# Reordering of the Vector engine's per-trip work in the graph-attention software pipeline

A Trainium2 kernel in raw Bass, reviewed for correctness before it was run.

## The reference

~~~python
import numpy as np
import jax
import jax.numpy as jnp
def _softmax(x, axis=-1):
    return jax.nn.softmax(x, axis=axis)
def _gelu(x):
    return jax.nn.gelu(x, approximate=True)
def _silu(x):
    return jax.nn.silu(x)
def _sigmoid(x):
    return jax.nn.sigmoid(x)
def _layernorm(x, axis=-1, eps=1e-05):
    m = jnp.mean(x, axis=axis, keepdims=True)
    v = jnp.var(x, axis=axis, keepdims=True)
    return (x - m) / jnp.sqrt(v + eps)
def _scatter_add(tgt, idx, src, axis=0):
    return tgt.at[idx].add(src)
def _segment_sum(src, seg, n):
    return jax.ops.segment_sum(src, seg, n)
kernel_name = 'mk_adj_ffn_d2_adj_r2_209344'
def setup_inputs(seed: int=0):
    np.random.seed(seed)
    _w = jnp.asarray
    def _rec_inputs():
        import jax
        import jax.numpy as jnp
        _gk = jax.random.key(seed)
        x = -0.0002928 + 1 * jax.random.normal(jax.random.fold_in(_gk, 1), (32, 256, 128), jnp.float32)
        _w = (1.0 + jnp.arange(256, dtype=jnp.float32)) ** (-0.5)
        _w = _w / _w.mean()
        _pij = jnp.clip(0.0078125 * _w[:, None] * _w[None, :], 0.0, 1.0)
        _a = jax.random.uniform(jax.random.fold_in(_gk, 2), (256, 256)) < _pij
        adj = _a.astype(jnp.int32)
        return (x, adj)
    x, adj = _rec_inputs()
    def _L0_gnn_setup():
        import jax, jax.numpy as jnp
        import numpy as np
        LEAKY_ALPHA = 0.2
        key = jax.random.key(seed)
        k1, k2, k3, k4 = jax.random.split(key, 4)
        B, N, Fin, Fout = (8, 1024, 128, 128)
        h = jax.random.normal(k1, (B, N, Fin), dtype=jnp.float32)
        adj = jax.random.randint(k2, (N, N), 0, 2, dtype=jnp.int32)
        W = jax.random.normal(k3, (Fin, Fout), dtype=jnp.float32) * (1.414 * (6.0 / (Fin + Fout)) ** 0.5)
        a = jax.random.normal(k4, (2 * Fout, 1), dtype=jnp.float32) * (1.414 * (6.0 / (2 * Fout + 1)) ** 0.5)
        return {'h': h, 'adj': adj, 'W': W, 'a': a}
    _L0_gnn_all = _L0_gnn_setup()
    _L0_gnn_in = {k: v for k, v in _L0_gnn_all.items() if k in ('W', 'a')}
    del _L0_gnn_all
    def _L0_ffn_setup():
        import jax, jax.numpy as jnp
        import numpy as np
        C = 128
        EPS = 1e-05
        N_ITERS = 30
        def _layernorm(x, w, bias):
            mu = jnp.mean(x, axis=-1, keepdims=True)
            var = jnp.mean(jnp.square(x - mu), axis=-1, keepdims=True)
            return (x - mu) * jax.lax.rsqrt(var + EPS) * w + bias
        key = jax.random.key(seed)
        kx, kw, kb, klw, klb = jax.random.split(key, 5)
        x = jax.random.normal(kx, (8, 1024, C), dtype=jnp.float32)
        bound = 1.0 / np.sqrt(C)
        W = jax.random.uniform(kw, (C, C), minval=-bound, maxval=bound, dtype=jnp.float32)
        b = jax.random.uniform(kb, (C,), minval=-bound, maxval=bound, dtype=jnp.float32)
        ln_w = jnp.ones((C,), dtype=jnp.float32)
        ln_b = jnp.zeros((C,), dtype=jnp.float32)
        return {'x': x, 'ln_w': ln_w, 'ln_b': ln_b, 'W': W, 'b': b}
    _L0_ffn_all = _L0_ffn_setup()
    _L0_ffn_in = {k: v for k, v in _L0_ffn_all.items() if k in ('ln_w', 'ln_b', 'W', 'b')}
    del _L0_ffn_all
    def _L1_gnn_setup():
        import jax, jax.numpy as jnp
        import numpy as np
        NEG_BIG = -9000000000000000.0
        key = jax.random.key(seed)
        k1, k2, k3, k4 = jax.random.split(key, 4)
        bs, N, Fin, Fout = (8, 1024, 128, 128)
        x = jax.random.normal(k1, (bs, N, Fin), dtype=jnp.float32)
        adj = jax.random.randint(k2, (N, N), 0, 2, dtype=jnp.int32)
        W = jax.random.normal(k3, (Fin, Fout), dtype=jnp.float32) * (1.414 / np.sqrt(Fin))
        a = jax.random.normal(k4, (2 * Fout, 1), dtype=jnp.float32) * 0.1
        return {'x': x, 'adj': adj, 'W': W, 'a': a}
    _L1_gnn_all = _L1_gnn_setup()
    _L1_gnn_in = {k: v for k, v in _L1_gnn_all.items() if k in ('W', 'a')}
    del _L1_gnn_all
    def _L1_ffn_setup():
        import jax, jax.numpy as jnp
        import numpy as np
        B, S, D, F, E, K = (8, 1024, 128, 512, 8, 2)
        key = jax.random.key(seed)
        ks = jax.random.split(key, 10)
        s = 0.02
        return {'x': jax.random.normal(ks[0], (B, S, D), dtype=jnp.float32), 'Wr': jax.random.normal(ks[1], (D, E), dtype=jnp.float32) * s, 'W1s': jax.random.normal(ks[2], (D, F), dtype=jnp.float32) * s, 'b1s': jnp.zeros((F,), dtype=jnp.float32), 'W2s': jax.random.normal(ks[3], (F, D), dtype=jnp.float32) * s, 'b2s': jnp.zeros((D,), dtype=jnp.float32), 'W1p': jax.random.normal(ks[4], (E, D, F), dtype=jnp.float32) * s, 'b1p': jnp.zeros((E, F), dtype=jnp.float32), 'W2p': jax.random.normal(ks[5], (E, F, D), dtype=jnp.float32) * s, 'b2p': jnp.zeros((E, D), dtype=jnp.float32)}
    _L1_ffn_all = _L1_ffn_setup()
    _L1_ffn_in = {k: v for k, v in _L1_ffn_all.items() if k in ('Wr', 'W1s', 'b1s', 'W2s', 'b2s', 'W1p', 'b1p', 'W2p', 'b2p')}
    del _L1_ffn_all
    return {'x': x, 'adj': adj, 'L0_gnn_W': _L0_gnn_in['W'], 'L0_gnn_a': _L0_gnn_in['a'], 'L0_ffn_ln_w': _L0_ffn_in['ln_w'], 'L0_ffn_ln_b': _L0_ffn_in['ln_b'], 'L0_ffn_W': _L0_ffn_in['W'], 'L0_ffn_b': _L0_ffn_in['b'], 'L1_gnn_W': _L1_gnn_in['W'], 'L1_gnn_a': _L1_gnn_in['a'], 'L1_ffn_Wr': _L1_ffn_in['Wr'], 'L1_ffn_W1s': _L1_ffn_in['W1s'], 'L1_ffn_b1s': _L1_ffn_in['b1s'], 'L1_ffn_W2s': _L1_ffn_in['W2s'], 'L1_ffn_b2s': _L1_ffn_in['b2s'], 'L1_ffn_W1p': _L1_ffn_in['W1p'], 'L1_ffn_b1p': _L1_ffn_in['b1p'], 'L1_ffn_W2p': _L1_ffn_in['W2p'], 'L1_ffn_b2p': _L1_ffn_in['b2p']}
def reference(x, adj, L0_gnn_W, L0_gnn_a, L0_ffn_ln_w, L0_ffn_ln_b, L0_ffn_W, L0_ffn_b, L1_gnn_W, L1_gnn_a, L1_ffn_Wr, L1_ffn_W1s, L1_ffn_b1s, L1_ffn_W2s, L1_ffn_b2s, L1_ffn_W1p, L1_ffn_b1p, L1_ffn_W2p, L1_ffn_b2p):
    import jax
    import jax.numpy as jnp
    def _L0_gnn_ref(h, adj, W, a):
        import jax, jax.numpy as jnp
        import numpy as np
        LEAKY_ALPHA = 0.2
        Fout = W.shape[1]
        Wh = jnp.einsum('bnf,fo->bno', h, W)
        a1 = a[:Fout, 0]
        a2 = a[Fout:, 0]
        s_i = Wh @ a1
        s_j = Wh @ a2
        e = jax.nn.leaky_relu(s_i[:, :, None] + s_j[:, None, :], negative_slope=LEAKY_ALPHA)
        N = Wh.shape[1]
        mask = (adj > 0) | jnp.eye(N, dtype=bool)
        e = jnp.where(mask[None, :, :], e, -jnp.inf)
        attention = jax.nn.softmax(e, axis=-1)
        attention = jnp.nan_to_num(attention, nan=0.0)
        h_prime = jnp.einsum('bij,bjo->bio', attention, Wh)
        return jax.nn.elu(h_prime)
    def _L0_ffn_ref(x, ln_w, ln_b, W, b):
        import jax, jax.numpy as jnp
        import numpy as np
        C = 128
        EPS = 1e-05
        N_ITERS = 30
        def _layernorm(x, w, bias):
            mu = jnp.mean(x, axis=-1, keepdims=True)
            var = jnp.mean(jnp.square(x - mu), axis=-1, keepdims=True)
            return (x - mu) * jax.lax.rsqrt(var + EPS) * w + bias
        def step(h, _):
            h = h + 0.01 * jnp.tanh(h)
            h = h * jax.nn.sigmoid(h)
            h = _layernorm(h, ln_w, ln_b)
            h = jnp.einsum('bsc,dc->bsd', h, W) + b
            return (h, None)
        x, _ = jax.lax.scan(step, x, None, length=N_ITERS)
        return x
    def _L1_gnn_ref(x, adj, W, a):
        import jax, jax.numpy as jnp
        import numpy as np
        NEG_BIG = -9000000000000000.0
        alpha = 0.2
        h = jnp.matmul(x, W)
        Fout = h.shape[-1]
        a1, a2 = (a[:Fout, 0], a[Fout:, 0])
        s1 = jnp.einsum('bnf,f->bn', h, a1)
        s2 = jnp.einsum('bnf,f->bn', h, a2)
        e = jax.nn.leaky_relu(s1[:, :, None] + s2[:, None, :], negative_slope=alpha)
        attention = jnp.where(adj[None, :, :] > 0, e, NEG_BIG)
        attention = jax.nn.softmax(attention, axis=-1)
        h_prime = jnp.matmul(attention, h)
        return jax.nn.elu(h_prime)
    def _L1_ffn_ref(x, Wr, W1s, b1s, W2s, b2s, W1p, b1p, W2p, b2p):
        import jax, jax.numpy as jnp
        import numpy as np
        B, S, D, F, E, K = (8, 1024, 128, 512, 8, 2)
        gelu = lambda t: jax.nn.gelu(t, approximate=False)
        shared = gelu(x @ W1s + b1s) @ W2s + b2s
        rw = jax.nn.softmax(x @ Wr, axis=-1)
        topw, topi = jax.lax.top_k(rw, K)
        topw = topw / jnp.sum(topw, axis=-1, keepdims=True)
        mask = jnp.sum(jax.nn.one_hot(topi, E, dtype=topw.dtype) * topw[..., None], axis=-2)
        h = gelu(jnp.einsum('bsd,edf->bsef', x, W1p) + b1p)
        priv = jnp.einsum('bsef,efd->bsed', h, W2p) + b2p
        routed = jnp.einsum('bsed,bse->bsd', priv, mask)
        return shared + routed
    x = x + _L0_gnn_ref(_layernorm(x, axis=-1), adj, L0_gnn_W, L0_gnn_a)
    x = x + _L0_ffn_ref(_layernorm(x, axis=-1), L0_ffn_ln_w, L0_ffn_ln_b, L0_ffn_W, L0_ffn_b)
    x = x + _L1_gnn_ref(_layernorm(x, axis=-1), adj, L1_gnn_W, L1_gnn_a)
    x = x + _L1_ffn_ref(_layernorm(x, axis=-1), L1_ffn_Wr, L1_ffn_W1s, L1_ffn_b1s, L1_ffn_W2s, L1_ffn_b2s, L1_ffn_W1p, L1_ffn_b1p, L1_ffn_W2p, L1_ffn_b2p)
    return x
_drawn_inputs = setup_inputs
def setup_inputs(seed=0):
    import zlib
    import numpy as np
    out = dict(_drawn_inputs(seed))
    spreads = {'L0_ffn_ln_w': (1.0, 0.2),
     'L0_ffn_ln_b': (0.0, 0.1),
     'L1_ffn_b1s': (0.0, 0.8),
     'L1_ffn_b2s': (0.0, 0.1),
     'L1_ffn_b1p': (0.0, 0.8),
     'L1_ffn_b2p': (0.0, 0.268)}
    factors = {'L1_ffn_W1p': 3.5, 'L1_ffn_W2p': 3.157}
    for name, (base, spread) in spreads.items():
        noise = np.random.default_rng([zlib.crc32(name.encode()), seed]).standard_normal(out[name].shape)
        drawn = base * np.exp(spread * noise) if base else spread * noise
        out[name] = jnp.asarray(drawn.astype(out[name].dtype))
    for name, factor in factors.items():
        out[name] = (out[name] * factor).astype(out[name].dtype)
    return out
~~~

## The kernel before

This version passed the check below.

Parts that the change does not touch are left out, as marked.

~~~python
from contextlib import ExitStack
import concourse.bass as bass
from concourse import mybir
ACT = mybir.ActivationFunctionType
ALU = mybir.AluOpType
AX = mybir.AxisListType
F32 = mybir.dt.float32
BF16 = mybir.dt.bfloat16
I32 = mybir.dt.int32
P = 128
C = 128
B, N = 32, 256
HB = N // P
T = B * HB
EPS = 1e-5
BIG = 2.0 ** 100
ALPHA = 0.2
ITERS = 30
GT4 = 4
G = T // GT4
SETS = G // 4
HS = 100.0
E, F = 8, 512
FC = F // P
ES = E + 1
PARTS = 2
TP = T // PARTS
R = 256
RS = R // P
CR = C + 2
NCH = 2 * TP * P // R + E - 1
GP = G // PARTS
class Item:
    def __init__(self, i, slot):
        self.i, self.slot = i, slot
    def first(self, n):
        return isinstance(self.i, int) and self.i < n
def build_program(nc, x, adj, gW0, ga0, lnw, lnb, fW, fb, gW1, ga1, Wr, W1s, b1s, W2s, b2s, W1p, b1p, W2p, b2p, out):
    with ExitStack() as ctx:
        def sb(name, shape, dt=F32):
            return ctx.enter_context(nc.sbuf_tensor(name, shape, dt))
        def sem(name):
            return ctx.enter_context(nc.semaphore(name))
        ps = ctx.enter_context(nc.psum_tensor("ps", [P, 8, 512], F32))
        X = sb("X", [P, T * C])
        ident = sb("ident", [P, P])
        ones = sb("ones", [P, P])
        half = sb("half", [P, T])
        cap = sb("cap", [P, 2, HB, N])
        adj_i = sb("adj_i", [P, HB, N], I32)
        edge = sb("edge", [P, HB, N])
        gW = [sb(f"gW{n}", [P, C]) for n in range(2)]
        gA = [sb(f"gA{n}", [P, 2]) for n in range(2)]
        gWT = [sb(f"gWT{n}", [P, C]) for n in range(2)]
        Wext = [sb(f"Wext{n}", [P, C + 2]) for n in range(2)]
        wa2 = [sb(f"wa2{n}", [P, 1]) for n in range(2)]
        Wa2b = [sb(f"Wa2b{n}", [P, P]) for n in range(2)]
        fWd = sb("fWd", [P, C])
        lnw_b = sb("lnw_b", [P, C])
        lnb_b = sb("lnb_b", [P, C])
        fb_c = sb("fb_c", [P, 1])
        fWw = sb("fWw", [P, C])
        fWl = sb("fWl", [P, C])
        fsum = sb("fsum", [P, 2])
        fmean = sb("fmean", [P, 1])
        fWc = sb("fWc", [P, C])
        WT = sb("WT", [P, C])
        v3 = sb("v3", [P, 4])
        v3h = sb("v3h", [P, 4], BF16)
        vrow = sb("vrow", [3, 512], BF16)
        ones3 = sb("ones3", [3, P], BF16)
        Wr_s = sb("Wr_s", [P, E])
        W1s_s = sb("W1s_s", [P, F])
        W2s_s = sb("W2s_s", [P, FC, C])
        b1 = sb("b1", [P, ES, FC])
        b2 = sb("b2", [ES, C])
        spare = sb("spare", [P, T * C])
        taken = [0]
        def scratch(*shape):
            n = 1
            for d in shape:
                n *= d
            a = spare[:, taken[0]:taken[0] + n]
            taken[0] += n
            names = "abcd"[:len(shape)]
            return a.rearrange(f"p ({' '.join(names)}) -> p {' '.join(names)}", **dict(zip(names[1:], shape[1:])))
        st = sb("st", [P, 2, HB, 6])
        mv = sb("mv", [P, 2, HB, 2])
        ve = sb("ve", [P, 2, HB])
        rstd = sb("rstd", [P, 2, HB])
        xn = scratch(2, HB, C)
        xnT = scratch(2, N)
        wh = scratch(4, HB, C + 2)
        GTr = sb("GTr", [P, G, 512])
        q = GTr[:, 0:2, :].rearrange("p k (t n) -> p k t n", t=HB)
        w02 = GTr[:, 2:4, :].rearrange("p k (t n) -> p k t n", t=HB)
        S = sb("S", [P, 2, HB])
        z2 = sb("z2", [P, 2, HB])
        nmean = sb("nmean", [P, 2, HB])
        nr = sb("nr", [P, 2, HB])
        n1 = sb("n1", [P, 2, HB])
        nm = sb("nm", [P, 2, HB])
        pr = GTr[:, 4:6, :].rearrange("p k (t n) -> p k t n", t=HB)
        rsum = sb("rsum", [P, 4, HB])
        rinv = sb("rinv", [P, 2, HB])
        prT = GTr[:, 6:8, :].rearrange("p k (t n) -> p k t n", t=HB)
        hn = scratch(2, HB, C)
        he = scratch(2, HB, C)
        t2 = scratch(2, HB, C)
        t3 = scratch(2, HB, C)
        fst = sb("fst", [P, T, 6])
        fmv = sb("fmv", [P, T, 2])
        fve = sb("fve", [P, T])
        frs = sb("frs", [P, T])
        frh = sb("frh", [P, T])
        TH = sb("TH", [P, 2, 4, 512])
        wide = sb("wide", [P, T * CR])
        GG = wide[:, 0:T * C].rearrange("p (a b n) -> p a b n", a=4, n=512)
        cst = sb("cst", [P, 2, 16, 6])
        vd = sb("vd", [P, 2, 16])
        vs2 = sb("vs2", [P, 2, 16])
        vdd = sb("vdd", [P, 2, 16])
        vv = sb("vv", [P, 2, 16])
        vr = sb("vr", [P, 2, 16])
        vvar = sb("vvar", [P, 2, 16])
        s_w1 = sem("graph_weights_loaded")
        s_w2 = sem("chain_weights_loaded")
        s_w3 = sem("expert_weights_loaded")
        s_x = sem("x_loaded")
        s_out = sem("out_stored")
        s_id0 = sem("ident_zeroed")
        s_id = sem("ident_ready")
        s_c = sem("consts_ready")
        s_prep = sem("prep_vector")
        s_prepT = sem("prep_tensor")
        s_ready = sem("weights_ready")
        def graph_sems(n):
            names = ("stats1 stats var rstd nr xn xnT_ps xnT wh_ps wh score w02 leaky probs prT_ps prT pv rinv hn he t2 t3 done").split()
            return {k: sem(f"g{n}_{k}") for k in names}
        gs = [graph_sems(0), graph_sems(1)]
        fs = {k: sem(f"f_{k}") for k in
              "st1 st2 ve rs rh z0 z tanh hp silu bn var pow scaled_p scaled_v tr gt out".split()}
        es = {k: sem(f"e_{k}") for k in
              ("st1 stats ve rs xn xT_ps xT lg math lgsub exp onehot prefix w pos consts iota zero "
               "wb wT_ps wT up hid y added comb1 comb").split()}
        cs = {k: sem(f"c_{k}") for k in "xT_ps xT weights up hid y same ycopy ydst".split()}
        c_load = [sem(f"c_load_{u}") for u in range(4)]
        c_store = [sem(f"c_store_{u}") for u in range(2)]
        s_pad = sem("pad_rows_zeroed")
        s_zeros = sem("zeros_ready")
        s_scatter = [sem(f"scattered_{h}") for h in range(PARTS)]
        s_experts = sem("routed_weights_loaded")
        s_back = [sem(f"results_loaded_{g}") for g in range(G)]
        def Xb(b):
            return X[:, bass.ds(b * (HB * C), HB * C)].rearrange("p (t c) -> p t c", t=HB)
        ctx.enter_context(nc.allow_non_contiguous_dma(reason="small columns of weights, once"))
        block = ctx.enter_context(nc.Block())
        WLOADS = 22
        XCH = 8
        def loads(sp):
            sp.dma_start(adj_i[:], adj.rearrange("(t p) j -> p t j", p=P)).then_inc(s_w1, 16)
            for n, (w, a) in enumerate(((gW0, ga0), (gW1, ga1))):
                sp.dma_start(gW[n][:], w).then_inc(s_w1, 16)
                sp.dma_start(gA[n][:], a.rearrange("(t p) o -> p (t o)", p=P)).then_inc(s_w1, 16)
            xs = x.rearrange("b (t p) c -> p (b t) c", p=P)
            n = T // XCH
            for k in range(XCH):
                sp.dma_start(X[:, k * n * C:(k + 1) * n * C].rearrange("p (t c) -> p t c", c=C),
                             xs[:, k * n:(k + 1) * n, :]).then_inc(s_x, 16)
                if k == 0:
                    sp.dma_start(fWd[:], fW).then_inc(s_w2, 16)
                    sp.dma_start(lnw_b[:], lnw.rearrange("(a c) -> a c", a=1).broadcast_to([P, C])).then_inc(s_w2, 16)
                    sp.dma_start(lnb_b[:], lnb.rearrange("(a c) -> a c", a=1).broadcast_to([P, C])).then_inc(s_w2, 16)
                    sp.dma_start(fb_c[:], fb.rearrange("(c a) -> c a", a=1)).then_inc(s_w2, 16)
            sp.dma_start(Wr_s[:], Wr).then_inc(s_w3, 16)
            sp.dma_start(W1s_s[:], W1s).then_inc(s_w3, 16)
            sp.dma_start(W2s_s[:], W2s.rearrange("(k p) d -> p k d", p=P)).then_inc(s_w3, 16)
            for e in range(E):
                sp.dma_start(b1[:, e], b1p[e].rearrange("(k p) -> p k", p=P)).then_inc(s_w3, 16)
            sp.dma_start(b1[:, E], b1s.rearrange("(k p) -> p k", p=P)).then_inc(s_w3, 16)
            sp.dma_start(b2[0:E, :], b2p).then_inc(s_w3, 16)
            sp.dma_start(b2[E:ES, :], b2s.rearrange("(a c) -> a c", a=1)).then_inc(s_w3, 16)
        def graph_vector(v, n, start):
            g = gs[n]
            start(v)
            def body(s):
                a, c, b = s.back(-1), s.back(1), s.back(2)
                if a:
                    for t in range(HB):
                        if t == 0 and not a.first(2):
                            v.wait_ge(g["xn"], a.i - 1)
                        nc.vector.bn_stats(st[:, a.slot, t, :], Xb(a.i)[:, t, :]).then_inc(g["stats1"], 1)
                if b:
                    v.wait_ge(g["w02"], b.i + 1)
                if c:
                    v.wait_ge(g["wh"], c.i + 1)
                    if not c.first(2):
                        v.wait_ge(g["probs"], c.i - 1)
                if b:
                    k = b.slot
                    for t in range(HB):
                        if a and t == 1:
                            v.wait_ge(g["stats1"], HB * a.i + HB)
                        last = nc.vector.scalar_tensor_tensor(out=q[:, k, t, :], in0=q[:, k, t, :],
                                                              scalar=wh[:, b.w4, t, C:C + 1], in1=w02[:, k, t, :],
                                                              op0=ALU.add, op1=ALU.max)
                    last.then_inc(g["leaky"], 1)
                if c:
                    k = c.slot
                    w4 = c.w4
                    sj = ps[:, 2 + k, 0:N]
                    for t in range(HB):
                        nc.vector.tensor_tensor_reduce(q[:, k, t, :], sj, cap[:, n, t, :], 1.0, -3.0e38, ALU.add,
                                                       ALU.max, S[:, k, t:t + 1]).then_inc(g["score"], 1)
                if a:
                    if not b:
                        v.wait_ge(g["stats1"], HB * a.i + HB)
                    for t in range(HB):
                        last = nc.vector.bn_aggr(mv[:, a.slot, t, :], st[:, a.slot, t, :])
                    last.then_inc(g["stats"], 1)
                if c:
                    v.wait_ge(g["score"], 5 * c.i + 2)
                    nc.vector.tensor_tensor(z2[:, k, :], S[:, k, :], wh[:, w4, :, C], ALU.add).then_inc(g["score"], 1)
                if a:
                    v.wait_ge(g["stats"], a.i + 1)
                    nc.vector.tensor_scalar(ve[:, a.slot, :], mv[:, a.slot, :, 1], EPS, None, ALU.add)
                    nc.vector.tensor_scalar(nmean[:, a.slot, :], mv[:, a.slot, :, 0], -1.0, None,
                                            ALU.mult).then_inc(g["var"], 1)
                if c:
                    v.wait_ge(g["score"], 5 * c.i + 3)
                    nc.vector.tensor_scalar(n1[:, k, :], z2[:, k, :], -ALPHA, None, ALU.mult).then_inc(g["score"], 1)
                d = s.back(4)
                if d:
                    nc.vector.reciprocal(rinv[:, d.slot, :], rsum[:, d.w4, :]).then_inc(g["rinv"], 1)
                if c:
                    v.wait_ge(g["score"], 5 * c.i + 4)
                    nc.vector.scalar_tensor_tensor(out=nm[:, k, :], in0=z2[:, k, :], scalar=-1.0, in1=n1[:, k, :],
                                                   op0=ALU.mult, op1=ALU.min).then_inc(g["score"], 1)
                if d:
                    v.wait_ge(g["rinv"], d.i + 1)
                    v.wait_ge(g["pv"], d.i + 1)
                    if not d.first(2):
                        v.wait_ge(g["t3"], d.i - 1)
                    nc.vector.tensor_tensor(hn[:, d.slot], ps[:, 6 + d.slot, 0:N].rearrange("p (t c) -> p t c", t=HB),
                                            rinv[:, d.slot, :].unsqueeze(2).broadcast_to([P, HB, C]),
                                            ALU.mult).then_inc(g["hn"], 1)
                f = s.back(5)
                if f:
                    v.wait_ge(g["t2"], f.i + 1)
                    if not f.first(2):
                        v.wait_ge(g["done"], f.i - 1)
                    nc.vector.scalar_tensor_tensor(out=t3[:, f.slot], in0=hn[:, f.slot], scalar=0.0, in1=t2[:, f.slot],
                                                   op0=ALU.max, op1=ALU.add).then_inc(g["t3"], 1)
            graph_pipeline(v, body)
        def graph_pool(p, n):
            g = gs[n]
            def body(s):
                a, e, f = s.back(-1), s.back(5), s.back(6)
                if a:
                    p.wait_ge(g["var"], a.i + 1)
                    if not a.first(2):
                        p.wait_ge(g["xn"], a.i - 1)
                    nc.gpsimd.tensor_tensor(rstd[:, a.slot, :], ve[:, a.slot, :], half[:, 0:HB],
                                            ALU.pow).then_inc(g["rstd"], 1)
                if f:
                    p.wait_ge(g["t3"], f.i + 1)
                    nc.gpsimd.tensor_tensor(Xb(f.i), Xb(f.i), t3[:, f.slot], ALU.add).then_inc(g["done"], 1)
                if e:
                    p.wait_ge(g["he"], e.i + 1)
                if a:
                    p.wait_ge(g["rstd"], a.i + 1)
                    nc.gpsimd.tensor_tensor(nr[:, a.slot, :], nmean[:, a.slot, :], rstd[:, a.slot, :],
                                            ALU.mult).then_inc(g["nr"], 1)
                if e:
                    nc.gpsimd.tensor_scalar(t2[:, e.slot], he[:, e.slot], 1.0, -1.0, ALU.min,
                                            ALU.add).then_inc(g["t2"], 1)
            graph_pipeline(p, body)
        def graph_tensor(t_, n):
            g = gs[n]
            def body(s):
                d = s.back(3)
                if d:
                    t_.wait_ge(g["probs"], d.i + 1)
                    if not d.first(2):
                        t_.wait_ge(g["prT"], d.i - 1)
                    for j in range(HB):
                        for i in range(HB):
                            last = nc.tensor.transpose(ps[:, 4 + d.slot, j * N + i * P:j * N + (i + 1) * P],
                                                       pr[:, d.slot, i, j * P:(j + 1) * P], ident[:])
                    last.then_inc(g["prT_ps"], 1)
                a = s.back(0)
                if a:
                    t_.wait_ge(g["xn"], a.i + 1)
                    if not a.first(1):
                        t_.wait_ge(g["xnT"], a.i)
                    for t in range(HB):
                        last = nc.tensor.transpose(ps[:, 0, t * P:(t + 1) * P], xn[:, a.slot, t, :], ident[:])
                    last.then_inc(g["xnT_ps"], 1)
                e = s.back(4)
                if e:
                    t_.wait_ge(g["prT"], e.i + 1)
                    if not e.first(2):
                        t_.wait_ge(g["hn"], e.i - 1)
                    for i in range(HB):
                        for j in range(HB):
                            last = nc.tensor.matmul(ps[:, 6 + e.slot, i * C:(i + 1) * C],
                                                    prT[:, e.slot, j, i * P:(i + 1) * P], wh[:, e.w4, j, 0:C],
                                                    start=(j == 0), stop=(j == HB - 1))
                    last.then_inc(g["pv"], 1)
                if a:
                    t_.wait_ge(g["xnT"], a.i + 1)
                    if not a.first(2):
                        t_.wait_ge(g["score"], 5 * a.i - 8)
                    nc.tensor.matmul(ps[:, 2 + a.slot, 0:N], Wa2b[n][:], xnT[:, a.slot, :], start=True, stop=True)
                    if not a.first(1):
                        t_.wait_ge(g["wh"], a.i)
                    for t in range(HB):
                        last = nc.tensor.matmul(ps[:, 1, t * (C + 2):(t + 1) * (C + 2)],
                                                xnT[:, a.slot, t * P:(t + 1) * P], Wext[n][:], start=True, stop=True)
                    last.then_inc(g["wh_ps"], 1)
            graph_pipeline(t_, body)
        def graph_scalar(a_, n):
            g = gs[n]
            def body(s):
                a = s.back(0)
                if a:
                    a_.wait_ge(g["nr"], a.i + 1)
                    if not a.first(2):
                        a_.wait_ge(g["xnT_ps"], a.i - 1)
                    for t in range(HB):
                        last = nc.scalar.activation(xn[:, a.slot, t, :], Xb(a.i)[:, t, :], ACT.Identity,
                                                    scale=rstd[:, a.slot, t:t + 1], bias=nr[:, a.slot, t:t + 1])
                    last.then_inc(g["xn"], 1)
                c = s.back(2)
                if c:
                    a_.wait_ge(g["score"], 5 * c.i + 5)
                    a_.wait_ge(g["leaky"], c.i + 1)
                    if not c.first(2):
                        a_.wait_ge(g["prT_ps"], c.i - 1)
                    if not c.first(4):
                        a_.wait_ge(g["rinv"], c.i - 3)
                    for t in range(HB):
                        last = nc.scalar.activation(pr[:, c.slot, t, :], q[:, c.slot, t, :], ACT.Exp,
                                                    bias=nm[:, c.slot, t:t + 1], accum_out=rsum[:, c.w4, t:t + 1])
                    last.then_inc(g["probs"], 1)
                if a:
                    a_.wait_ge(g["xnT_ps"], a.i + 1)
                    if not a.first(2):
                        a_.wait_ge(g["wh_ps"], a.i - 1)
                    nc.scalar.copy(xnT[:, a.slot, :], ps[:, 0, 0:N]).then_inc(g["xnT"], 1)
                d = s.back(3)
                if d:
                    a_.wait_ge(g["prT_ps"], d.i + 1)
                    if not d.first(2):
                        a_.wait_ge(g["pv"], d.i - 1)
                    nc.scalar.copy(prT[:, d.slot].rearrange("p j n -> p (j n)"),
                                   ps[:, 4 + d.slot, :]).then_inc(g["prT"], 1)
                w = s.back(1)
                if w:
                    a_.wait_ge(g["score"], 5 * w.i + 2)
                    if not w.first(2):
                        a_.wait_ge(g["leaky"], w.i - 1)
                    for t in range(HB):
                        last = nc.scalar.activation(w02[:, w.slot, t, :], q[:, w.slot, t, :], ACT.Identity, scale=ALPHA,
                                                    bias=wh[:, w.w4, t, C + 1:C + 2])
                    last.then_inc(g["w02"], 1)
                if a:
                    a_.wait_ge(g["wh_ps"], a.i + 1)
                    if not a.first(4):
                        a_.wait_ge(g["pv"], a.i - 3)
                    nc.scalar.copy(wh[:, a.w4].rearrange("p t c -> p (t c)"),
                                   ps[:, 1, 0:HB * (C + 2)]).then_inc(g["wh"], 1)
                e = s.back(4)
                if e:
                    a_.wait_ge(g["hn"], e.i + 1)
                    if not e.first(2):
                        a_.wait_ge(g["t2"], e.i - 1)
                    nc.scalar.activation(he[:, e.slot], hn[:, e.slot], ACT.Exp).then_inc(g["he"], 1)
            graph_pipeline(a_, body)
        def graph_pipeline(eng, body):
            pipeline4(eng, body, B)
        def pipeline4(eng, body, total):
            lo, un = 8, 4
            trips = (total - 1 - lo) // un
            class S4:
                def __init__(self, v, r):
                    self.v, self.r = v, r
                def back(self, lag):
                    if isinstance(self.v, int):
                        i = self.v - lag
                        if not 0 <= i < total:
                            return None
                        it = Item(i, i % 2)
                        it.w4 = i % 4
                        return it
                    it = Item(self.v - lag, (self.r - lag) % 2)
                    it.w4 = (self.r - lag) % 4
                    return it
            for s in range(-1, lo):
                body(S4(s, s % 4))
            with eng.Fori(0, trips) as k:
                for u in range(un):
                    body(S4(k * un + (lo + u), u))
            for s in range(lo + un * trips, total + 7):
                body(S4(s, s % 4))
        NS = ITERS * SETS
        def chain_vector(v):
            def stats(r):
                for t in range(16 * r, 16 * r + 16):
                    if t % 16 == 0 and r >= 2:
                        v.wait_ge(fs["st2"], r - 1)
                    nc.vector.bn_stats(fst[:, t, :], X[:, t * C:(t + 1) * C]).then_inc(fs["st1"], 1)
                for t in range(16 * r, 16 * r + 16):
                    v.wait_ge(fs["st1"], t + 1)
                    last = nc.vector.bn_aggr(fmv[:, t, :], fst[:, t, :])
                last.then_inc(fs["st2"], 1)
                v.wait_ge(fs["st2"], r + 1)
                nc.vector.tensor_scalar(fve[:, 16 * r:16 * r + 16], fmv[:, 16 * r:16 * r + 16, 1], EPS, None,
                                        ALU.add).then_inc(fs["ve"], 1)
            def first(L, j):
                gidx = 4 * L + j
                if j == 0:
                    v.wait_ge(fs["rs"], L + 1)
                    nc.vector.tensor_scalar(frh[:, 16 * L:16 * L + 16], frs[:, 16 * L:16 * L + 16], HS, None,
                                            ALU.mult).then_inc(fs["rh"], 1)
                    v.wait_ge(fs["rh"], L + 1)
                if L >= 1:
                    v.wait_ge(fs["hp"], gidx - 3)
                for i in range(4):
                    t = 4 * gidx + i
                    last = nc.vector.tensor_scalar(ps[:, j, i * C:(i + 1) * C], X[:, t * C:(t + 1) * C],
                                                   fmv[:, t, 0:1], frh[:, t:t + 1], ALU.subtract, ALU.mult)
                last.then_inc(fs["z0"], 1)
            def slot(L, r, hps=True, lag1=True, lag2=True, firsts=False):
                def hp(j):
                    v.wait_ge(fs["tanh"], L * 4 + (j + 1))
                    nc.vector.tensor_tensor(TH[:, r % 2, j, :], ps[:, j, :], TH[:, r % 2, j, :],
                                            ALU.add).then_inc(fs["hp"], 1)
                    if firsts:
                        first(L + 1, j)
                def bn(M, k, q, j):
                    v.wait_ge(fs["silu"], M * 4 + (j + 1))
                    for i in range(4):
                        nc.vector.bn_stats(cst[:, k, 4 * j + i, :], GG[:, q, j, i * C:(i + 1) * C]).then_inc(fs["bn"], 1)
                k = (r - 1) % 2
                M = L - 1
                if hps:
                    hp(0)
                if lag1:
                    bn(M, k, (r - 1) % 4, 3)
                if hps:
                    hp(1)
                f6 = cst[:, k]
# ... lines 454 to 597 left out
        def prep_vector(v):
# ... lines 599 to 610 left out
            for t in range(HB):
                e = edge[:, t, t * P:(t + 1) * P]
                link(nc.vector.tensor_tensor(e, e, ident[:], ALU.max))
            link(nc.vector.tensor_scalar(cap[:, 0], edge[:], -1.0, BIG, ALU.add, ALU.mult))
            for n in range(2):
# ... lines 616 to 644 left out
        PREP = 5 + 10 + 14 + 1
# ... lines 646 to 659 left out
        rows_in = [nc.dram_tensor(f"rows_in{h}", (NCH * R, CR), F32, kind="Internal").ap() for h in range(PARTS)]
        rows_out = [nc.dram_tensor(f"rows_out{h}", (2 * TP * P + 2 * R, C), F32, kind="Internal").ap()
# ... lines 662 to 665 left out
        YB = spare[:].rearrange("p (g k t c) -> p g k t c", g=GP, k=2, c=C)
        YA = wide[:, 0:T * C].rearrange("p (g k t c) -> p g k t c", g=GP, k=2, c=C)
# ... lines 668 to 732 left out
        def route_vector(v):
            v.wait_ge(gs[1]["done"], B)
            def stats(gi):
                for t in range(4 * gi, 4 * gi + 4):
# ... lines 737 to 770 left out
            lps = ps[:, 2, :].rearrange("p (t e) -> p t e", e=E)
            link(nc.vector.tensor_reduce(mx[:], lps, AX.X, ALU.max))
            nc.vector.tensor_tensor(lg[:], lps, bc(mx[:]), ALU.subtract).then_inc(es["lgsub"], 1)
            v.wait_ge(es["exp"], 1)
# ... lines 775 to 778 left out
            for k in range(2):
                link(nc.vector.tensor_reduce(mx[:], lg[:], AX.X, ALU.max))
                link(nc.vector.tensor_tensor(c1[:], lg[:], bc(mx[:]), ALU.is_equal))
                link(nc.vector.tensor_tensor(c1[:], c1[:], row(down8[:]), ALU.mult))
                link(nc.vector.tensor_reduce(mx[:], c1[:], AX.X, ALU.max))
                link(nc.vector.tensor_tensor(oh[:, k], c1[:], bc(mx[:]), ALU.is_equal))
                if k == 0:
# ... lines 786 to 862 left out
        def route_tensor(t_):
            t_.wait_ge(gs[1]["done"], B)
            t_.wait_ge(s_w3, 16 * 14)
            def logits(gi):
# ... lines 867 to 1064 left out
        def expert_weights(sp):
            sp.wait_ge(gs[1]["done"], B)
            for e in range(E):
                sp.dma_start(W1all[:, e, :], W1p[e]).then_inc(s_experts, 16)
# ... lines 1069 to 1163 left out
        def _(t_):
            prep_tensor(t_)
            t_.wait_ge(s_ready, 1)
            graph_tensor(t_, 0)
            t_.wait_ge(gs[0]["hn"], B)
            chain_tensor(t_)
            t_.wait_ge(fs["out"], G)
            graph_tensor(t_, 1)
            t_.wait_ge(gs[1]["hn"], B)
            moe_tensor(t_)
        @block.scalar
# ... lines 1175 to 1179 left out
_INS = ['x', 'adj', 'L0_gnn_W', 'L0_gnn_a', 'L0_ffn_ln_w', 'L0_ffn_ln_b', 'L0_ffn_W', 'L0_ffn_b', 'L1_gnn_W',
        'L1_gnn_a', 'L1_ffn_Wr', 'L1_ffn_W1s', 'L1_ffn_b1s', 'L1_ffn_W2s', 'L1_ffn_b2s', 'L1_ffn_W1p',
        'L1_ffn_b1p', 'L1_ffn_W2p', 'L1_ffn_b2p']
def kernel(**inputs):
# ... lines 1184 to 1189 left out
    for name in _INS:
        a = _np.ascontiguousarray(inputs[name])
        arrays[f"in_{name}"] = a
        args.append(nc.dram_tensor(f"in_{name}", a.shape, _mybir.dt.from_np(a.dtype), kind="ExternalInput").ap())
    out = nc.dram_tensor("out", (B, N, C), _mybir.dt.float32, kind="ExternalOutput").ap()
# ... lines 1195 to 1198 left out
~~~

## The change

The Vector trip of the graph layer is rearranged so that instructions whose inputs come from older items are issued earlier. The waits on `wh` and `probs`, which the score reduction of item `c` needs, move below the leaky step of item `b`. The ELU combination that writes `t3` for the item five trips back moves from the end of the trip to just ahead of the score reduction. Pool can then add `t3` into `X` sooner, and Vector has work to do while `wh` is still being copied out.

~~~diff
--- before.py
+++ after.py
@@ -191,12 +191,8 @@
                             v.wait_ge(g["xn"], a.i - 1)
                         nc.vector.bn_stats(st[:, a.slot, t, :], Xb(a.i)[:, t, :]).then_inc(g["stats1"], 1)
                 if b:
                     v.wait_ge(g["w02"], b.i + 1)
-                if c:
-                    v.wait_ge(g["wh"], c.i + 1)
-                    if not c.first(2):
-                        v.wait_ge(g["probs"], c.i - 1)
                 if b:
                     k = b.slot
                     for t in range(HB):
                         if a and t == 1:
@@ -204,8 +200,19 @@
                         last = nc.vector.scalar_tensor_tensor(out=q[:, k, t, :], in0=q[:, k, t, :],
                                                               scalar=wh[:, b.w4, t, C:C + 1], in1=w02[:, k, t, :],
                                                               op0=ALU.add, op1=ALU.max)
                     last.then_inc(g["leaky"], 1)
+                if c:
+                    v.wait_ge(g["wh"], c.i + 1)
+                    if not c.first(2):
+                        v.wait_ge(g["probs"], c.i - 1)
+                f = s.back(5)
+                if f:
+                    v.wait_ge(g["t2"], f.i + 1)
+                    if not f.first(2):
+                        v.wait_ge(g["done"], f.i - 1)
+                    nc.vector.scalar_tensor_tensor(out=t3[:, f.slot], in0=hn[:, f.slot], scalar=0.0, in1=t2[:, f.slot],
+                                                   op0=ALU.max, op1=ALU.add).then_inc(g["t3"], 1)
                 if c:
                     k = c.slot
                     w4 = c.w4
                     sj = ps[:, 2 + k, 0:N]
@@ -243,15 +250,8 @@
                         v.wait_ge(g["t3"], d.i - 1)
                     nc.vector.tensor_tensor(hn[:, d.slot], ps[:, 6 + d.slot, 0:N].rearrange("p (t c) -> p t c", t=HB),
                                             rinv[:, d.slot, :].unsqueeze(2).broadcast_to([P, HB, C]),
                                             ALU.mult).then_inc(g["hn"], 1)
-                f = s.back(5)
-                if f:
-                    v.wait_ge(g["t2"], f.i + 1)
-                    if not f.first(2):
-                        v.wait_ge(g["done"], f.i - 1)
-                    nc.vector.scalar_tensor_tensor(out=t3[:, f.slot], in0=hn[:, f.slot], scalar=0.0, in1=t2[:, f.slot],
-                                                   op0=ALU.max, op1=ALU.add).then_inc(g["t3"], 1)
             graph_pipeline(v, body)
         def graph_pool(p, n):
             g = gs[n]
             def body(s):
~~~

## The check

The check is the build for the chip, then a run in the instruction-level simulator with its race detector on. The run must end, and the outputs must be finite and agree with the reference within bounds. The ways it can end:

A. it passes
B. a data race: two accesses to the same memory (SBUF, PSUM or DRAM) that nothing orders, a PSUM bank conflict among them
C. a semaphore race: a wait that different increments can meet, or an increment or clear that is not ordered with a wait and can change what the wait sees
D. deadlock or hang: instructions wait on each other for ever, whether the build finds the cycle, the simulator stops, or the run times out
E. NaN or inf turns up in an output or on the way
F. wrong values: finite, but they differ from the reference by more than the check allows
G. a read of memory that was never written or still holds another tile's data, or an access out of bounds
H. the build refuses the kernel: no space, an operand or instruction that the hardware rules do not allow, or a check of the builder such as low-precision accumulation
I. the chip stops the program with an error

## The review, before the run

Trip `s` on Vector handles a = s+1, c = s-1, b = s-2, d = s-4 and f = s-5. Every engine runs the same trip range through `pipeline4`.

**Least trusted: the early `t3` and its wait on `t2`.** Vector trip s now runs in this order:
- `bn_stats` for a and the leaky step for b
- `v.wait_ge(g["t2"], f.i + 1)` and `t3`
- score for c, `bn_aggr`, then `ve`/`nmean`, which carries `.then_inc(g["var"], 1)`

So at trip s the wait is t2 >= s-4, and it stands in front of the `var` increment for item s+1.

The only producer of `t2` is `graph_pool`. There `a, e, f = s.back(-1), s.back(5), s.back(6)`, so item s-5 gets its `t2` in Pool's trip s. That trip opens with `p.wait_ge(g["var"], a.i + 1)`, that is var >= s+2. The `t2` instruction is the last of the trip, after `rstd`, the `done` add, the `he` wait and `nr`.

Numbers at s = 5:
- Vector trips -1 to 4 have raised `var` six times.
- Pool trip 4 has e = -1, which `back` turns into None, so `t2` is still 0.
- Vector trip 5 has f = 0 and waits for t2 >= 1.
- Pool trip 5 has a = 6 and waits for var >= 7.
- The seventh `var` increment is in Vector trip 5, behind the `t2` wait. The first `t2` increment is in Pool trip 5, behind the `var` wait.

Neither can move. The Trainium skill's "PSUM — Partial Sum Buffer" gives the Vector and GpSimd queues as strict FIFO, so Pool cannot run `t2` ahead of its `var` wait. No other code increments `t2` or `var` of the same layer. Since `B` is 32, a exists at trip 5, so the drain's missing a does not open the cycle. In the old order `var` came before the `t2` wait within the trip, which is why the same pairing worked.

Could an earlier trip fail first? Trips -1 to 4 have no f, so only the two moved waits differ there.

**Leaky without the `wh` wait in front.** It reads `wh[:, b.w4, t, C:C+1]` of item s-2. Vector waited for that item at trip s-1, when it was c. Safe.

**Leaky without the `probs` wait in front.** It rewrites `q[:, b.slot]`. The Exp reader of item b-2 in that slot was waited for before score at trip s-1. ScalarE's `w02` read of b's `q` is covered by `v.wait_ge(g["w02"], b.i + 1)`. Safe.

**Score's own operands.** `wh` and `probs` are still waited for before `tensor_tensor_reduce`, so `ps[:, 2 + k]` and `q[:, c.slot]` stay ordered. PSUM use is unchanged.

**`hn` and `t3` hazards.** `t3` reads `hn` of item s-5, ordered through hn, he and t2. Rewriting `hn` at d still waits for t3 >= d.i-1, and rewriting `t3` waits for done >= f.i-1. Both are right by slot.

**The other waits on the way to trip 5.** w02 >= 4 and wh >= 5 come from ScalarE trip 4. `he` of item 0 also comes from that trip, after `hn` of item 0 from Vector trip 4. All are reachable, so the run does arrive at the cycle.

**Counts.** `score` still rises by 5 per item, and `leaky`, `var`, `t3` and `hn` by 1. No increment is lost.

**Shapes, dtypes, numerics.** The moved instruction is identical to the old one, so nothing changes here.

Chances: A 2%, B 1%, C 1%, D 95%, E 0%, F 1%, G 0%, H 0%, I 0%.

Forecast: D

## The result

The version deadlocked.

~~~text
DeadlockException: Deadlock detected!
simulate(): machine quiescent with 17 timeline(s) still parked — deadlock:
  core 0 I-10804: parked on DeviceAcquire { device: Engine { engine: DVE, component: WAIT_STAGE }, role: OTHER, parts: DeviceParts { mask: 65535, mode: 0 } }
  core 0 I-10805: parked on DeviceAcquire { device: Engine { engine: DVE, component: WAIT_STAGE }, role: OTHER, parts: DeviceParts { mask: 65535, mode: 0 } }
  core 0 I-4008: parked on SemWait { wait: SyncWait { sync_type: semaphore, id: 113, ant_name: Some("g0_var"), wait_mode: sem_ge_imm, wait_value: Some(7), wait_reg: None }, receive_overhead_ns: 8 }
  core 0 I-492: parked on SemWait { wait: SyncWait { sync_type: semaphore, id: 131, ant_name: Some("g0_t2"), wait_mode: sem_ge_imm, wait_value: Some(1), wait_reg: None }, receive_overhead_ns: 7 }
  core 0 I-493: parked on DeviceAcquire { device: Engine { engine: DVE, component: WAIT_STAGE }, role: OTHER, parts: DeviceParts { mask: 65535, mode: 0 } }
  core 0 I-494: parked on DeviceAcquire { device: Engine { engine: DVE, component: WAIT_STAGE }, role: OTHER, parts: DeviceParts { mask: 65535, mode: 0 } }
  core 0 I-495: parked on DeviceAcquire { device: Engine { engine: DVE, component: WAIT_STAGE }, role: OTHER, parts: DeviceParts { mask: 65535, mode: 0 } }
  core 0 I-496: parked on DeviceAcquire { device: Engine { engine: DVE, component: WAIT_STAGE }, role: OTHER, parts: DeviceParts { mask: 65535, mode: 0 } }
  core 0 I-498: parked on DeviceAcquire { device: Engine { engine: DVE, component: WAIT_STAGE }, role: OTHER, parts: DeviceParts { mask: 65535, mode: 0 } }
  core 0 I-500: parked on DeviceAcquire { device: Engine { engine: DVE, component: WAIT_STAGE }, role: OTHER, parts: DeviceParts { mask: 65535, mode: 0 } }
  core 0 I-506: parked on DeviceAcquire { device: Engine { engine: DVE, component: ISSUE_QUEUE }, role: OTHER, parts: DeviceParts { mask: 65535, mode: 0 } }
  core 0 I-5566: parked on SemWait { wait: SyncWait { sync_type: semaphore, id: 116, ant_name: Some("g0_xn"), wait_mode: sem_ge_imm, wait_value: Some(7), wait_reg: None }, receive_overhead_ns: 12 }
  core 0 I-8497: parked on SemWait { wait: SyncWait { sync_type: semaphore, id: 121, ant_name: Some("g0_score"), wait_mode: sem_ge_imm, wait_value: Some(22), wait_reg: None }, receive_overhead_ns: 4 }
  core 0 I-89: parked on SemWait { wait: SyncWait { sync_type: semaphore, id: 156, ant_name: Some("g1_done"), wait_mode: sem_ge_imm, wait_value: Some(32), wait_reg: None }, receive_overhead_ns: 0 }
  Core 0: DVE waits
~~~

## The repair

A later version passed the same check. Against the failing version:

~~~diff
--- before.py
+++ after.py
@@ -199,19 +199,19 @@
                             v.wait_ge(g["stats1"], HB * a.i + HB)
                         last = nc.vector.scalar_tensor_tensor(out=q[:, k, t, :], in0=q[:, k, t, :],
                                                               scalar=wh[:, b.w4, t, C:C + 1], in1=w02[:, k, t, :],
                                                               op0=ALU.add, op1=ALU.max)
                     last.then_inc(g["leaky"], 1)
                 if c:
                     v.wait_ge(g["wh"], c.i + 1)
                     if not c.first(2):
                         v.wait_ge(g["probs"], c.i - 1)
-                f = s.back(5)
+                f = s.back(6)
                 if f:
                     v.wait_ge(g["t2"], f.i + 1)
                     if not f.first(2):
                         v.wait_ge(g["done"], f.i - 1)
                     nc.vector.scalar_tensor_tensor(out=t3[:, f.slot], in0=hn[:, f.slot], scalar=0.0, in1=t2[:, f.slot],
                                                    op0=ALU.max, op1=ALU.add).then_inc(g["t3"], 1)
                 if c:
                     k = c.slot
                     w4 = c.w4
@@ -249,19 +249,19 @@
                     if not d.first(2):
                         v.wait_ge(g["t3"], d.i - 1)
                     nc.vector.tensor_tensor(hn[:, d.slot], ps[:, 6 + d.slot, 0:N].rearrange("p (t c) -> p t c", t=HB),
                                             rinv[:, d.slot, :].unsqueeze(2).broadcast_to([P, HB, C]),
                                             ALU.mult).then_inc(g["hn"], 1)
             graph_pipeline(v, body)
         def graph_pool(p, n):
             g = gs[n]
             def body(s):
-                a, e, f = s.back(-1), s.back(5), s.back(6)
+                a, e, f = s.back(-1), s.back(5), s.back(7)
                 if a:
                     p.wait_ge(g["var"], a.i + 1)
                     if not a.first(2):
                         p.wait_ge(g["xn"], a.i - 1)
                     nc.gpsimd.tensor_tensor(rstd[:, a.slot, :], ve[:, a.slot, :], half[:, 0:HB],
                                             ALU.pow).then_inc(g["rstd"], 1)
                 if f:
                     p.wait_ge(g["t3"], f.i + 1)
                     nc.gpsimd.tensor_tensor(Xb(f.i), Xb(f.i), t3[:, f.slot], ALU.add).then_inc(g["done"], 1)
@@ -395,19 +395,19 @@
                         return it
                     it = Item(self.v - lag, (self.r - lag) % 2)
                     it.w4 = (self.r - lag) % 4
                     return it
             for s in range(-1, lo):
                 body(S4(s, s % 4))
             with eng.Fori(0, trips) as k:
                 for u in range(un):
                     body(S4(k * un + (lo + u), u))
-            for s in range(lo + un * trips, total + 7):
+            for s in range(lo + un * trips, total + 8):
                 body(S4(s, s % 4))
         NS = ITERS * SETS
         def chain_vector(v):
             def stats(r):
                 for t in range(16 * r, 16 * r + 16):
                     if t % 16 == 0 and r >= 2:
                         v.wait_ge(fs["st2"], r - 1)
                     nc.vector.bn_stats(fst[:, t, :], X[:, t * C:(t + 1) * C]).then_inc(fs["st1"], 1)
                 for t in range(16 * r, 16 * r + 16):
~~~

## Which parts matter

Each of these was run through the same check:

- only the part of the repair at lines 208 to 208 (from `f = s.back(5)`) of the failing version: passed the check
- only the part of the repair at lines 258 to 258 (from `a, e, f = s.back(-1), s.back(5), s.back(6)`) of the failing version: deadlocked, as before
- only the part of the repair at lines 404 to 404 (from `for s in range(lo + un * trips, total + 7):`) of the failing version: deadlocked, as before

## Why

The fault is where the moved `t3` block now stands, together with its lag. With `f = s.back(5)`, Vector waits on `v.wait_ge(g["t2"], f.i + 1)` before it reaches the instruction with `.then_inc(g["var"], 1)` for `a = s.back(-1)`.

In code order, Vector's trip has the `t2` wait first and the `var` increment later. Pool's trip has `p.wait_ge(g["var"], a.i + 1)` first and `.then_inc(g["t2"], 1)` last. With `e = s.back(5)`, Pool produces `t2` of item s-5 in its own trip s. So within one trip number, each engine's increment stands behind its wait for the other's.

Trip 5 is the first trip with an f:
- Vector trips -1 to 4 have raised `var` six times, for items 0 to 5.
- Pool trip 4 has no e, so `t2` is 0.
- Vector trip 5 has f.i = 0 and waits for `t2` >= 1. The seventh `var` increment lies behind that wait.
- Pool trip 5 has a.i = 6 and waits for `var` >= 7. The first `t2` increment lies behind that wait.

The tool names both of these: `g0_var` with `wait_value: Some(7)` and `g0_t2` with `wait_value: Some(1)`. The instructions parked on DVE `WAIT_STAGE` and `ISSUE_QUEUE` queue up on the stalled Vector engine.

The other parked waits are consequences:
- `g0_score` >= 22 fits ScalarE trip 5, where w.i = 4 and 5*4+2 = 22. Vector's score for item 4 comes after its `t2` wait. The value 22 also fits a Vector line and a Tensor line, but Vector is held at `t2` and Tensor at `xn`.
- `g0_xn` >= 7 is Tensor trip 6, with a.i = 6. ScalarE has not left trip 5.
- `g1_done` >= 32 belongs to the second graph layer, which never starts.

In the version before the change, `var` preceded the `t2` wait in Vector's trip, so Pool could pass its wait and deliver `t2`.

The line of the repair that removes the fault is line 208, `f = s.back(6)` in Vector. Trip s then needs `t2` of item s-6, which Pool produced in trip s-1, after a `var` wait that Vector trip s-1 satisfies. The cycle is gone, so this is a cure. That part alone passed the check.

It also keeps the other orders. Rewriting `hn` for d = s-4 needs `t3` >= s-5, which the `t3` of item s-6 earlier in the same trip supplies. Pool's unchanged `s.back(6)` needs `t3` of item s-6, which Vector issues in the same trip, before the `var` that Pool already awaits in every trip that has an a.

Line 258, Pool's `s.back(7)`, changes which item's `t3` Pool awaits and adds into `X` in a trip. Alone it deadlocked as before, because `t2` still follows the `var` wait. With line 208 it gives Pool one trip of slack and is not needed.

Line 404, `total + 8`, adds a drain trip that the stalled run never reaches. Alone it deadlocked. By count it is not needed even with lag 7: the old range ends at s = 38, and item 31 at lag 7 falls on trip 38. Lines 208 and 258 together without 404 were not run.

The runs do not show whether leaving the lag at 5 and moving `var` ahead of the early `t3` would also work (not run).

## On a chip

A chip would hang too: the two engines wait on semaphores that each would raise only later in its own stream, and no timing can break that. This rests on the code's instruction order and on the Trainium skill, whose PSUM page gives the Vector and GpSimd queues as strict FIFO and whose page "Debugging Trainium Hangs" lists unsatisfiable semaphore waits as a cause of hangs. No run on a chip is shown.

## The review in hindsight

The review was right in letter, cause and trip. The deciding step was to write Vector's trip in its new order and set it against Pool's: "The seventh `var` increment is in Vector trip 5, behind the `t2` wait. The first `t2` increment is in Pool trip 5, behind the `var` wait." The tool printed the same pair, `t2` >= 1 and `var` >= 7.

Two further checks made this a forecast rather than a suspicion. It showed that `B` is 32, so an a exists at trip 5 and the cycle cannot be open there. It also showed that the earlier waits, `w02` >= 4, `wh` >= 5 and `he` of item 0, are all reachable, so none of these stops the run first. The `hn` and `t3` slot hazards that it called safe gave no trouble in the run with only line 208 changed, which passed; that run has a lag of 6, so it does not test them at the lag of 5 that the review looked at.

## What to carry to other kernels

When a wait is moved earlier in a pipelined trip, list every increment that it now stands in front of. Then ask whether the awaited engine needs one of them before it can make the awaited increment in the same trip number. Work this out at the first trip in which the moved stage has an item. If the two block each other, raising the consumer's lag by one trip can break the cycle, as the run with only the lag changed shows; then recheck slot reuse and the drain range by count.
